# A change to a kernel

A Trainium2 kernel in raw Bass. Each change is traced through the code before it is run; then its result is given, and at the end why.

## The inputs

The reference program's inputs, by name, type and shape:

~~~text
x: float32 [100000, 128]
src: int32 [25000]
dst: int32 [25000]
edge_attr_50: float32 [25000, 50]
edge_weight: float32 [25000]
L0_gnn_W_n2m: float32 [128, 64]
L0_gnn_W_edge: float32 [50, 64]
L0_gnn_W_q: float32 [64, 64]
L0_gnn_b_q: float32 [64]
L0_gnn_W_k: float32 [64, 64]
L0_gnn_b_k: float32 [64]
L0_gnn_W_v: float32 [64, 64]
L0_gnn_b_v: float32 [64]
L0_gnn_W_e: float32 [64, 64]
L0_gnn_W_skip: float32 [64, 64]
L0_gnn_b_skip: float32 [64]
L0_gnn_W_beta: float32 [192, 1]
L0_gnn_W_m2n: float32 [64, 128]
L1_gnn_w1: float32 [128, 128]
L1_gnn_w2: float32 [128, 128]
L1_gnn_b: float32 [128]
~~~

## The kernel

This version passes the check below. Parts that the changes do not touch are left out, as marked.

~~~python
from contextlib import ExitStack
import concourse.bass as bass
from concourse import mybir
F32 = mybir.dt.float32
BF16 = mybir.dt.bfloat16
I32 = mybir.dt.int32
ALU = mybir.AluOpType
ACT = mybir.ActivationFunctionType
AX_X = mybir.AxisListType.X
P = 128
D = 128
DM = 64
R = 50
H = 4
C = DM // H
NJ = 4
GN = NJ * P
U = 4
EPS = 1e-5
TOP = 88.0
FAR = 1e38
LEAD = 60.0
NZ = 3
NP = 1
PADDED, FILLS, FILL_E, DROPS, R_O, DSTEPS, ROWS = range(1, 8)
QSCALE = 1.0 / C ** 0.5
def wait(eng, sem, value):
    if not (isinstance(value, int) and value <= 0):
        eng.wait_ge(sem, value)
def live(k, lag, n):
    return not isinstance(k, int) or 0 <= k - lag < n
def back(k, u, it, lag):
    return k - lag, (u - lag) % U, it + (u - lag) // U
def uses(n, slot):
    return -(-(n - slot) // U)
def run_steps(eng, n, lag, step):
    first, whole = max(1, -(-lag // U)), (n - 1) // U
    for k in range(first * U):
        step(k, k % U, k // U)
    with eng.Fori(first, whole) as it:
        for u in range(U):
            step(it * U + u, u, it)
    for k in range(whole * U, n + lag):
        step(k, k % U, k // U)
def all_steps(n, lag, step):
    for k in range(n + lag):
        step(k, k % U, k // U)
def gnn_kernel(nc, x, xT, src, dst, ea, eaT, ew, w_n2mT, w_edgeT, w_q, b_q, w_k, b_k, w_v, b_v,
               w_e, w_skip, b_skip, w_beta, w_m2n, w_1, w_2, b_1, out):
    N = x.shape[0]
    E = src.shape[1]
    T = -(-E // (P * U)) * U
    EP = P * T
    G = -(-N // (GN * U)) * U
    assert G == T and G * GN - N < GN and EP - E < T
    VLAST = T - (EP - E)
    T2 = T // 2
    T4 = T // NJ
    G1 = T2 // 2
    GC = G1 + 8
    E1 = 8
    UV = 12
    UZ = 10
    KQ = 2
    TC = T // 4
    SCANS = H + H * C
    h_tab = nc.dram_tensor("h_tab", (N, D), F32, kind="Internal").ap()
    h_two = nc.dram_tensor("h_two", (GC * GN, D), F32, kind="Internal").ap()
    hd_scr = nc.dram_tensor("hd_scr", (T2, P, 2 * D), F32, kind="Internal").ap()
    dst_tab = nc.dram_tensor("dst_s", (EP + 2, 1), I32, kind="Internal").ap()
    ea_s = nc.dram_tensor("ea_s", (EP, R), F32, kind="Internal").ap()
    ea_t = ea_s.rearrange("(p t) r -> p t r", p=P)
    eaT_s = nc.dram_tensor("eaT_s", (T2, R, 2 * P), F32, kind="Internal").ap()
    agg_scr = nc.dram_tensor("agg_scr", (EP, D), F32, kind="Internal").ap()
    agg_pt = agg_scr.rearrange("(p t) d -> p t d", p=P)
    src_tab = nc.dram_tensor("src_s", (E, 1), I32, kind="Internal").ap()
    ew_tab = nc.dram_tensor("ew_s", (E, 1), F32, kind="Internal").ap()
    dst_s, src_s, ew_s = (tab.rearrange("n a -> a n") for tab in (dst_tab, src_tab, ew_tab))
    with ExitStack() as ctx:
        def sb(name, shape, dt=F32):
            return ctx.enter_context(nc.sbuf_tensor(name, shape, dt))
        def sem(name):
            return ctx.enter_context(nc.semaphore(name))
        pt = ctx.enter_context(nc.psum_tensor("pt", [P, 2, 512], F32))
        pk = ctx.enter_context(nc.psum_tensor("pk", [P, 2, 512], F32))
        pd = ctx.enter_context(nc.psum_tensor("pd", [P, 2, NJ, 256], F32))
        pd_bank = pd[:, :, :, :].rearrange("p s (b j) n -> p s b (j n)", b=2)
# ... lines 88 to 91 left out
        val = sb("val", [P, H, C, T])
        alpha = sb("alpha", [P, H, T])
        scan_buf = sb("scan_buf", [P, H * (4 * T + 1)])
        def scan_part(first, n):
            return scan_buf[:, H * first:H * (first + n)].rearrange("p (h t) -> p h t", h=H)
        cexp = scan_part(0, T)
# ... lines 98 to 103 left out
        sidx = sb("sidx", [P, T], I32)
        ring_a = sb("ring_a", [P, U, D])
        ring_b = sb("ring_b", [P, U, D])
        pair = sb("pair", [P, 2, 2 * D])
        carg = pair[:, 0, 0:D]
        ea_in = sb("ea_in", [P, 1, R])
        q_sb = sb("q_sb", [P, 2, DM])
        prod = sb("prod", [P, 2, DM])
        own = sb("own", [P, 5 * D])
        o3 = own[:, 2 * D:4 * D].rearrange("p (i n) -> p i n", i=2)
        xg = sb("xg", [P, U, GN])
        hd_own = own[:, 0:2 * D]
        oT = [ring_b[:, 0, :], ring_b[:, 1, :], own[:, 4 * D:5 * D]]
        mloc = [own[:, 0:2 * (T + 1)].rearrange("p (h t) -> p h t", h=2), sb("mloc_b", [P, 2, T + 1])[:, :, :]]
        decay = own[:, 2 * (T + 1):2 * (T + 1) + H * TC].rearrange("p (h t) -> p h t", h=H)
        hd2 = [ring_a[:, 0:2, :].rearrange("p a f -> p (a f)"), ring_a[:, 2:4, :].rearrange("p a f -> p (a f)"),
               ring_b[:, 2:4, :].rearrange("p a f -> p (a f)"), hd_own]
        stats_b = sb("stats_b", [P, U, 2, 3])
        lv_b = sb("lv_b", [P, U, 2])
        rs_b = sb("rs_b", [P, U, 2])
        nb_b = sb("nb_b", [P, U, 2])
        xgT = scan_buf[:, 0:U * GN].rearrange("p (u n) -> p u n", u=U)
# ... lines 126 to 131 left out
        em = sb("em", [P, 2, NJ])
        ep = sb("ep", [P, 2, NJ])
# ... lines 134 to 138 left out
        def rs_of(ju, i):
            return rs[:, ju, i // 2, i % 2:i % 2 + 1]
        def nb_of(ju, i):
            return nb[:, ju, i // 2, i % 2:i % 2 + 1]
        def mean_of(ju, i):
            return stats[:, ju, i // 2, i % 2, 1:2]
        ident = sb("ident", [P, P])
# ... lines 146 to 149 left out
        r_o = sb("r_o", [P, 2, D + 1])
# ... lines 151 to 178 left out
        CH = EP // 8
# ... lines 180 to 208 left out
        fade = sb("fade", [P, 2 * H])
        carn = prod[:, :, :].rearrange("p a n -> p (a n)")[:, 0:DM + H]
        S = {n: sem(n) for n in (
            "w_in", "pad_in", "ea_cp", "ea_cp2", "z_cp", "edge_in", "setup", "ident", "wprod", "wcopy",
            "rows_in", "issued", "drop_in", "checked", "ordered",
            "g_all", "g_iota", "g_rank", "ranked", "g_one", "g_ea", "g_out", "g_back", "g_turn",
            "t_a", "xsT_a", "kv_a", "q_a", "v_a", "pr_a", "al_a",
            "mm_d1", "cl_d1", "em_d1", "ep_d1", "be_d1", "pre_d1", "bn_d1", "lv_d1", "rs_d1", "nb_d1", "na_d1",
            "piece_a", "log_a", "sc", "sc_pe", "sc_act",
            "os_b1", "t_b1", "oT_b1", "mm_b1", "cl_b1", "em_b1", "xb_b1", "ep_b1", "be_b1", "pre_b1", "bn_b1",
            "lv_b1", "rs_b1", "h_b1", "na_b1",
            "h_cp", "agg_b2", "run_b2", "skip_c", "agg_st", "x_in", "x_sc", "t_d2", "hT_d2", "mm_d2", "u_d2", "bn_d2", "lv_d2", "rs_d2", "out_d2", "na_d2",
            "t_c", "tc_c", "mm_c", "u_c", "bn_c", "lv_c", "rs_c", "z_c")}
        ring = {n: [sem(f"{n}{u}") for u in range(U)] for n in (
            "xsd_in", "xg_in", "xgT_in", "h_st",
            "hd_st", "h_sc", "hg_in", "z_st", "hd_in")}
        last = T // U * 16
        ring["ea_in"] = [sem(f"ea_in{i}") for i in range(2)]
        UG = 6
        hs_in = [sem(f"hs_in{i}") for i in range(UG)]
        n0 = N - GN
        def node0(g):
            return n0 if isinstance(g, int) and g == G - 1 else g * GN
        def rows_of(tab, g):
            b = node0(g)
            if isinstance(b, int):
                return tab[b:b + GN, :].rearrange("(p j) f -> p (j f)", j=NJ)
            return tab[bass.ds(b, GN), :].rearrange("(p j) f -> p (j f)", j=NJ)
        def store_group(eng, tab, st, j, ju):
            if isinstance(j, int) and j == G - 1:
                for q in range(U):
                    eng.wait_ge(ring[st][q], last - (16 if q == ju else 0))
            eng.dma_start(rows_of(tab, j), hout[ju]).then_inc(ring[st][ju], 16)
        val_row = val[:, :, :, :].rearrange("p h c t -> p (h c t)")
        hv_in = [sem(f"hv_in{i}") for i in range(UV)]
        z_sc = [sem(f"z_sc{i}") for i in range(UZ)]
        def z_rows(q):
            i = UV + q % UZ
            return val_row[:, i * GN:(i + 1) * GN]
        def h_rows(g):
            if g < G1:
                return xg[:, g % U, :]
            i = (g - G1) % UV
            return val_row[:, i * GN:(i + 1) * GN]
        def h_sem(g):
            return ring["hg_in"][g % U] if g < G1 else hv_in[(g - G1) % UV]
        def h_uses(g):
            return 16 * (g // U + 1) if g < G1 else 16 * ((g - G1) // UV + 1)
        def bank_of(g):
            return (g - G1 + 1) % 2 if g >= G1 else 0
        block = ctx.enter_context(nc.Block())
        @block.sync
        def _(sp):
            sp.wait_ge(S["setup"], PADDED)
            sp.dma_start(dst_s[0:1, 0:1], pad_i[0:1, P - 1:P]).then_inc(S["pad_in"], 16)
            sp.dma_start(dst_s[0:1, 1:E + 1], dst).then_inc(S["pad_in"], 16)
            sp.dma_start(dst_s[0:1, E + 1:EP + 2], pad_i[0:1, 0:EP + 1 - E]).then_inc(S["pad_in"], 16)
            sp.wait_ge(S["setup"], FILL_E)
            sp.dma_start(s_int[0:P - 1, :], src[0:1, 0:(P - 1) * T].rearrange("a (p t) -> (a p) t", t=T))\
                .then_inc(S["edge_in"], 16)
# ... lines 269 to 281 left out
            sp.wait_ge(S["setup"], R_O)
            sp.dma_start(r_o[DM:P, 1, :], r_o[0:DM, 0, :]).then_inc(S["rows_in"], 16)
            sp.wait_ge(S["ea_cp"], 16)
            sp.wait_ge(S["ordered"], 1)
            def step_a(k, u, it):
                j = k - 2
                if j >= 0 and j % 2 == 0:
                    if j == 2 * E1:
                        sp.wait_ge(S["ea_cp2"], 16)
                    wait(sp, S["kv_a"], j - 2)
                    sp.dma_start(pair[0:R, j // 2 % 2, :], eaT_s[j // 2, :, :]).then_inc(ring["ea_in"][j // 2 % 2], 16)
                if live(k, 0, T):
                    wait(sp, S["pre_d1"], k - U + 1)
                    sp.dma_start(xg[:, u, :], rows_of(x, k)).then_inc(ring["xg_in"][u], 16)
                    wait(sp, S["mm_d1"], k - U + 1)
                    sp.dma_start(xgT[:, u, :], xT[k, :, :]).then_inc(ring["xgT_in"][u], 16)
            all_steps(T, 2, step_a)
            for q in range(U):
                sp.wait_ge(ring["h_st"][q], last)
            def load_h(g):
                if U <= g < G1:
                    sp.wait_ge(S["u_d2"], g - U + 1)
                elif g >= G1 + UV:
                    sp.wait_ge(S["u_d2"], g - UV + 1)
                if g == G1:
                    sp.wait_ge(S["os_b1"], T2)
                if g == GC:
                    for q in range(U):
                        sp.wait_ge(ring["h_sc"][q], 32 * uses(T2, q))
                sp.dma_start(h_rows(g), rows_of(h_two if g < GC else h_tab, g)).then_inc(h_sem(g), 16)
            for g in range(GC):
                sp.dma_start(rows_of(h_two, g), rows_of(h_tab, g)).then_inc(S["h_cp"], 16)
            sp.wait_ge(S["h_cp"], 16 * GC)
            sp.wait_ge(S["mm_d1"], G)
            sp.wait_ge(S["pre_d1"], G)
# ... lines 317 to 328 left out
            for q in range(U):
                sp.wait_ge(ring["hd_st"][q], 16 * uses(T2, q))
            def store_agg(q):
                sp.wait_ge(S["run_b2"], NJ * q + NJ - 1)
                sp.dma_start(agg_pt[:, NJ * q:NJ * q + NJ, :], agg[:, NJ * q:NJ * q + NJ, :]).then_inc(S["agg_st"], 16)
# ... lines 334 to 350 left out
        def _(gp):
# ... lines 352 to 358 left out
            with gp.If(unsorted > 0):
# ... lines 360 to 404 left out
                with gp.Fori(0, T2) as q:
                    for i in range(2):
# ... lines 407 to 409 left out
                        gp.dma_start(eaT_s[bass.ds(q, 1), :, i * P:(i + 1) * P].rearrange("a r p -> p (a r)"),
                                     ea_in[:, 0, :], allow_slow_non_contiguous=True).then_inc(S["g_turn"], 16)
                        gp.wait_ge(S["g_turn"], q * 64 + (32 * i + 32))
                gp.wait_ge(S["g_back"], 7 * 16)
# ... lines 414 to 417 left out
                u = k % U
                if k >= U:
                    gp.wait_ge(S["t_a"], k - U + 1)
                gp.indirect_dma_start(out=ring_a[:, u, :], out_offset=None, in_=x[:, :],
                                      in_offset=bass.IndirectOffsetOnAxis(ap=gidx[:, k, 0:1], axis=0))\
                    .then_inc(ring["xsd_in"][u], 16)
                gp.indirect_dma_start(out=ring_b[:, u, :], out_offset=None, in_=x[:, :],
                                      in_offset=bass.IndirectOffsetOnAxis(ap=gidx[:, k, 1:2], axis=0))\
                    .then_inc(ring["xsd_in"][u], 16)
            for q in range(U):
                gp.wait_ge(ring["h_st"][q], last)
            gp.wait_ge(S["h_cp"], 16 * GC)
            for k in range(T2):
                u = k % U
                gp.wait_ge(S["h_b1"], k + 1)
                gp.wait_ge(S["na_b1"], k + 1)
                for i in range(2):
                    gp.indirect_dma_start(out=h_tab[:, :],
                                          out_offset=bass.IndirectOffsetOnAxis(ap=sidx[:, 2 * k + i:2 * k + i + 1], axis=0),
                                          in_=hd2[u][:, i * D:(i + 1) * D], in_offset=None, bounds_check=top_row,
                                          oob_is_err=False).then_inc(ring["h_sc"][u], 16)
            for q in range(U):
                gp.wait_ge(ring["h_sc"][q], 32 * uses(T2, q))
            gp.wait_ge(S["t_a"], T)
            gp.wait_ge(S["mm_b1"], T2)
            for q in range(U):
                gp.wait_ge(ring["hd_st"][q], 16 * uses(T2, q))
            for k in range(T):
                if k >= UG:
# ... lines 447 to 453 left out
            def scatter_quad(q):
                gp.wait_ge(S["z_c"], q + 1)
                for i in range(NJ):
                    k = NJ * q + i
                    gp.indirect_dma_start(out=out[:, :],
                                          out_offset=bass.IndirectOffsetOnAxis(ap=sidx[:, k:k + 1], axis=0),
                                          in_=z_rows(q)[:, i * D:(i + 1) * D], in_offset=None, bounds_check=top_row,
                                          oob_is_err=False).then_inc(z_sc[q % UZ], 16)
            for q in range(T4 - 4):
                scatter_quad(q)
            gp.wait_ge(S["agg_st"], 16 * T4)
            gp.indirect_dma_start(out=agg_x, out_offset=None, in_=agg_scr[:, :],
                                  in_offset=bass.IndirectOffsetOnAxis(ap=rows_x[:, 0:1], axis=0))\
                .then_inc(S["x_in"], 16)
            gp.indirect_dma_start(out=h_x, out_offset=None, in_=h_tab[:, :],
                                  in_offset=bass.IndirectOffsetOnAxis(ap=gidx[:, 0, 1:2], axis=0))\
                .then_inc(S["x_in"], 16)
            for q in range(T4 - 4, T4):
                scatter_quad(q)
            gp.wait_ge(S["sc"], 10)
            gp.indirect_dma_start(out=out[:, :],
                                  out_offset=bass.IndirectOffsetOnAxis(ap=rows_x[:, 1:2], axis=0),
                                  in_=z_x, in_offset=None, bounds_check=top_row, oob_is_err=False)\
                .then_inc(S["x_sc"], 16)
        @block.tensor
        def _(pe):
            pe.wait_ge(S["w_in"], 16 * 16)
            pe.matmul(pk[:, 0, 0:3 * DM], n2mT, kvq_w, start=True, stop=True).then_inc(S["wprod"], 1)
            pe.matmul(pk[0:R, 1, 0:DM], edgeT, e_w, start=True, stop=True).then_inc(S["wprod"], 1)
            pe.matmul(pt[0:DM, 0, 0:P], skip_w, n2mT, start=True, stop=True).then_inc(S["wprod"], 1)
            pe.wait_ge(S["wcopy"], 2)
            pe.matmul(pt[:, 1, 0:D + 1], wnsT, r_c[:, :], start=True, stop=True).then_inc(S["wprod"], 1)
            pe.matmul(pd[0:1, 0, 0, 0:D + 1], bskip, r_c[:, :], start=True, stop=True).then_inc(S["wprod"], 1)
            pe.wait_ge(S["wcopy"], 5)
            pe.wait_ge(S["rows_in"], 4 * 16)
            pe.wait_ge(S["ident"], 2)
            for k in range(T + 2):
                if k > 1:
# ... lines 492 to 502 left out
                if k < T:
# ... lines 504 to 509 left out
                    pe.transpose(pt[:, u % 2, 0:P], ring_b[:, u, :], ident[:, :])
                    pe.transpose(pt[:, u % 2, P:2 * P], ring_a[:, u, :], ident[:, :]).then_inc(S["t_a"], 1)
                    pe.wait_ge(ring["xgT_in"][u], 16 * (k // U + 1))
                    if k > 1:
                        pe.wait_ge(S["pre_d1"], k - 1)
                    for b in range(2):
                        pe.matmul(pd[:, u % 2, 2 * b:2 * b + 2, 0:D + 1], ones3[:, :], bias_x2,
                                  start=True, stop=False)
                        for j in (2 * b, 2 * b + 1):
                            mm = pe.matmul(pd[:, u % 2, j, 0:D + 1], xgT[:, u, j * P:(j + 1) * P], w_sx[:, 0:D + 1],
                                           start=False, stop=j % 2 == 1)
                    mm.then_inc(S["mm_d1"], 1)
            pe.wait_ge(S["sc"], 1)
            pe.transpose(pt[0:H, 0, 0:P], sum_a[:, 0:H], ident[:, :])
            pe.transpose(pt[0:H, 0, P:2 * P], sum_b[:, 0:H], ident[:, :]).then_inc(S["sc_pe"], 1)
            pe.wait_ge(S["sc"], 2)
            pe.transpose(pt[:, 1, 0:H], cumT[0:H, 0:P], ident[0:H, 0:H])
            pe.transpose(pt[:, 1, H:2 * H], cumT[0:H, 1:P + 1], ident[0:H, 0:H]).then_inc(S["sc_pe"], 1)
            pe.wait_ge(S["sc"], 4)
            pe.transpose(pt[0:DM + H, 0, 0:P], sum_a[:, 0:DM + H], ident[:, :])
            pe.transpose(pt[0:DM + H, 0, P:2 * P], sum_b[:, 0:DM + H], ident[:, :]).then_inc(S["sc_pe"], 1)
            pe.wait_ge(S["sc"], 5)
            pe.transpose(pt[:, 1, 0:DM + H], cumT[0:DM + H, 0:P], ident[0:DM + H, 0:DM + H]).then_inc(S["sc_pe"], 1)
            pe.wait_ge(S["sc"], 6)
            def b1_turn(k):
                pe.wait_ge(S["os_b1"], k + 1)
                if k > 0:
                    pe.wait_ge(S["oT_b1"], k)
                pe.transpose(pt[:, 1, 0:P], o3[:, k % 2, :], ident[:, :]).then_inc(S["t_b1"], 1)
            def b1_product(j):
                pe.wait_ge(S["oT_b1"], j + 1)
                if j > 1:
                    pe.wait_ge(S["pre_b1"], j - 1)
                for i in range(2):
                    o = pd_bank[:, j % 2, i, 0:2 * D + 1]
                    pe.matmul(o, ones3[:, :], bias3[:, 0:2 * D + 1], start=True, stop=False)
                    pe.matmul(o, xdT_all[:, 2 * j + i, :], w_sx[:, :], start=False, stop=False)
                    mm = pe.matmul(pd_bank[:, j % 2, i, 0:D + 1], oT[j % 3], r_o[:, i, :], start=False, stop=True)
                mm.then_inc(S["mm_b1"], 1)
            def d2_turn(g):
                pe.wait_ge(h_sem(g), h_uses(g))
                if g == G1:
                    pe.wait_ge(S["oT_b1"], T2)
                elif 0 < g <= G1 + 1:
                    pe.wait_ge(S["hT_d2"], g if g < G1 else g - 1)
                elif g > 0:
                    pe.wait_ge(S["hT_d2"], g - 1)
                for i in range(NJ):
                    mm = pe.transpose(pt[:, bank_of(g), i * P:(i + 1) * P], h_rows(g)[:, i * D:(i + 1) * D], ident[:, :])
                mm.then_inc(S["t_d2"], 1)
            def d2_product(g):
                pe.wait_ge(S["hT_d2"], g + 1)
                if g > 1:
                    pe.wait_ge(S["u_d2"], g - 1)
                pe.matmul(pk[:, g % 2, :].rearrange("p (j f) -> p j f", j=NJ), ones3[:, :], bias_z4,
                          start=True, stop=False)
                for i in range(NJ):
                    mm = pe.matmul(pk[:, g % 2, i * D:(i + 1) * D], xgT[:, g % 2, i * P:(i + 1) * P],
                                   w1_sb[:, :], start=False, stop=i == NJ - 1)
                mm.then_inc(S["mm_d2"], 1)
            b1_turn(0)
            b1_turn(1)
# ... lines 572 to 583 left out
            for k in range(T4 + 1):
                if k < T4:
# ... lines 586 to 592 left out
                    for i in range(NJ):
                        mm = pe.transpose(pd_bank[:, u, 1, i * P:(i + 1) * P], agg[:, NJ * k + i, :], ident[:, :])
                    mm.then_inc(S["t_c"], 1)
                if k > 0:
                    j = k - 1
# ... lines 598 to 601 left out
                        pe.wait_ge(S["u_d2"], G)
                    pe.matmul(pk[:, j % 2, :].rearrange("p (j f) -> p j f", j=NJ), ones3[:, :], bias_z4,
                              start=True, stop=False)
                    for i in range(NJ):
                        o = pk[:, j % 2, i * D:(i + 1) * D]
                        pe.matmul(o, xgT[:, j % 2, i * P:(i + 1) * P], w1_sb[:, :], start=False, stop=False)
                        mm = pe.matmul(o, xgT[:, 2 + j % 2, i * P:(i + 1) * P], w2_sb[:, :], start=False,
                                       stop=i == NJ - 1)
                    mm.then_inc(S["mm_c"], 1)
            pe.wait_ge(S["sc"], 7)
            pe.transpose(pt[:, 0, 0:P], run_a, ident[:, :])
            pe.transpose(pt[:, 0, P:2 * P], run_b, ident[:, :]).then_inc(S["sc_pe"], 1)
            pe.wait_ge(S["x_in"], 2 * 16)
            pe.transpose(pt[:, 1, 0:P], h_x, ident[:, :])
            pe.transpose(pt[:, 1, P:2 * P], agg_x, ident[:, :]).then_inc(S["sc_pe"], 1)
            pe.wait_ge(S["sc_act"], 6)
            pe.wait_ge(S["sc"], 8)
            pe.wait_ge(S["u_c"], T4)
            o = pk[:, 0, 0:D]
            pe.matmul(o, ones3[:, :], bias3[:, 2 * D + 1:3 * D + 1], start=True, stop=False)
            pe.matmul(o, hT_x, w1_sb[:, :], start=False, stop=False)
            pe.matmul(o, aggT_x, w2_sb[:, :], start=False, stop=False)
            pe.matmul(o, run_cumT[:, 0:P], w2_sb[:, :], start=False, stop=True).then_inc(S["sc_pe"], 1)
        def inv_std(act, spread, per, log_v, r, mv_sem, lv_sem, rs_sem, j):
            wait(act, mv_sem, j + 1)
            act.activation(log_v, spread, ACT.Ln, bias=eps_c[:, 0:1], scale=per).then_inc(lv_sem, 1)
            wait(act, lv_sem, j + 1)
            act.activation(r, log_v, ACT.Exp, scale=-0.5).then_inc(rs_sem, 1)
        def exp_minus(act, e, logit, sign, cl_sem, em_sem, j):
            act.activation(e, logit, ACT.Relu, bias=top_c[:, 0:1], scale=sign).then_inc(cl_sem, 1)
            wait(act, cl_sem, j + 1)
            act.activation(e, e, ACT.Exp, bias=top_c[:, 0:1], scale=-1.0).then_inc(em_sem, 1)
        eps_c = sb("eps_c", [P, 1])
        top_c = sb("top_c", [P, 1])
        @block.scalar
        def _(act):
# ... lines 638 to 663 left out
            def scale_rows(ju, n, first=0):
                for i in range(first, n):
                    ins = act.activation(hout[ju][:, i * D:(i + 1) * D], hpre[:, ju, i * D:(i + 1) * D],
                                         ACT.Identity, bias=nb_of(ju, i), scale=rs_of(ju, i))
                return ins
            act.wait_ge(S["z_cp"], 16)
            def chunk_exps(c):
                cols = slice(c * TC, (c + 1) * TC)
                act.wait_ge(S["log_a"], c + 1)
                act.activation(decay, decay, ACT.Exp)
                act.activation(alpha[:, :, cols], alpha[:, :, cols], ACT.Exp).then_inc(S["sc_act"], 1)
            def step_a(k, u, it):
# ... lines 676 to 707 left out
                if live(k, 1, T):
                    wait(act, S["lv_d1"], j + 1)
                    act.activation(rs[:, ju, :, :], lv[:, ju, :, :], ACT.Exp, scale=-0.5).then_inc(S["rs_d1"], 1)
                if live(k, 4, T):
                    g, gu, _ = back(k, u, it, 4)
                    wait(act, S["na_d1"], g + 1)
                    store_group(act, h_tab, "h_st", g, gu)
            all_steps(T, 4, step_a)
            chunk_exps(3)
            act.wait_ge(S["sc"], 3)
            act.activation(fade[:, :], fade[:, :], ACT.Exp)
            act.activation(cexp[:, :, :], cexp[:, :, :], ACT.Exp).then_inc(S["sc_act"], 1)
            def b1_evict(k):
                act.wait_ge(S["t_b1"], k + 1)
                if k > 2:
                    act.wait_ge(S["mm_b1"], k - 2)
                act.activation(oT[k % 3], pt[:, 1, 0:P], ACT.Copy).then_inc(S["oT_b1"], 1)
            def b1_gate(j):
                act.wait_ge(S["mm_b1"], j + 1)
                if j > 1:
                    act.wait_ge(S["pre_b1"], j - 1)
                exp_minus(act, em[:, j % 2, 0:2], pd_bank[:, j % 2, :, D], 1.0, S["cl_b1"], S["em_b1"], j)
                act.activation(pair[:, j % 2, :].rearrange("p (i f) -> p i f", i=2),
                               pd_bank[:, j % 2, :, D + 1:2 * D + 1], ACT.Copy).then_inc(S["xb_b1"], 1)
            def b1_rows(j):
                ju = j % U
                act.wait_ge(S["h_b1"], j + 1)
                if j >= U:
                    act.wait_ge(ring["h_sc"][ju], 32 * (j // U))
                    act.wait_ge(ring["hd_st"][ju], 16 * (j // U))
                for i in range(NP):
                    ins = act.activation(hd2[ju][:, i * D:(i + 1) * D], hpre_b[:, ju, i * D:(i + 1) * D],
                                         ACT.Identity, bias=nb_b[:, ju, i:i + 1], scale=rs_b[:, ju, i:i + 1])
                ins.then_inc(S["na_b1"], 1)
            def d2_evict(g):
                act.wait_ge(S["t_d2"], g + 1)
                if g > 1:
                    act.wait_ge(S["mm_d2"], g - 1)
                act.activation(xgT[:, g % 2, :], pt[:, bank_of(g), :], ACT.Copy).then_inc(S["hT_d2"], 1)
            def d2_rows(g):
                act.wait_ge(S["out_d2"], g + 1)
                if g >= U:
                    act.wait_ge(ring["z_st"][g % U], 16 * (g // U))
                scale_rows(g % U, NZ).then_inc(S["na_d2"], 1)
            def d2_store(g):
                act.wait_ge(S["na_d2"], g + 1)
                store_group(act, out, "z_st", g, g % U)
            def d2_spread(g):
                inv_std(act, stats[:, g % U, :, :, 2], 1.0 / D, lv[:, g % U, :, :], rs[:, g % U, :, :],
                        S["bn_d2"], S["lv_d2"], S["rs_d2"], g)
            act.wait_ge(S["sc"], 6)
            b1_evict(0)
            b1_evict(1)
            for s in range(T2 + 3):
                if s < T2:
                    b1_gate(s)
                if s + 2 < T2:
                    b1_evict(s + 2)
                if 0 <= s - 3:
                    b1_rows(s - 3)
# ... lines 768 to 780 left out
            def c_evict(k):
                u = k % 2
                act.wait_ge(S["t_c"], k + 1)
                if k > 1:
                    act.wait_ge(S["mm_c"], k - 1)
                else:
                    act.wait_ge(S["mm_d2"], G - 1 + k)
                act.activation(xgT[:, u, :], pd_bank[:, u, 0, :], ACT.Copy)
                act.activation(xgT[:, 2 + u, :], pd_bank[:, u, 1, :], ACT.Copy).then_inc(S["tc_c"], 1)
            def weigh_rows(t):
                act.wait_ge(hs_in[t % UG], 16 * (t // UG + 1))
                act.activation(agg[:, t, :], agg[:, t, :], ACT.Copy, scale=ew_t[:, t:t + 1]).then_inc(S["agg_b2"], 1)
            for g in range(G1, G + 5):
                if g < G:
# ... lines 795 to 810 left out
                    for t in range(NJ * (k + KQ), min(NJ * (k + KQ + 1), T)):
                        weigh_rows(t)
                if k > 0:
                    j = k - 1
                    inv_std(act, stats[:, j % U, :, :, 2], 1.0 / D, lv[:, j % U, :, :], rs[:, j % U, :, :],
                            S["bn_c"], S["lv_c"], S["rs_c"], j)
            act.wait_ge(S["sc_pe"], 6)
            act.activation(hT_x, pt[:, 1, 0:P], ACT.Copy)
            act.activation(aggT_x, pt[:, 1, P:2 * P], ACT.Copy).then_inc(S["sc_act"], 1)
            act.wait_ge(S["sc"], 9)
            act.activation(lv_x, stats_x[:, 0, 2:3], ACT.Ln, bias=eps_c[:, 0:1], scale=1.0 / D).then_inc(S["sc_act"], 1)
            act.wait_ge(S["sc_act"], 7)
            act.activation(rs_x, lv_x, ACT.Exp, scale=-0.5).then_inc(S["sc_act"], 1)
        @block.vector
        def _(dve):
            chain = [0]
            s_ch = sem("chain")
            def link(ins):
                chain[0] += 1
                ins.then_inc(s_ch, 1)
                dve.wait_ge(s_ch, chain[0])
# ... lines 832 to 916 left out
            def pair_stats(ju, pairs):
                for i in range(pairs):
                    two = hpre[:, ju, 2 * i * D:2 * (i + 1) * D].rearrange("p (j f) -> p f j", j=2)
                    ins = dve.bn_stats(stats[:, ju, i, :, :].rearrange("p j s -> p (j s)"), two)
                return ins
            def neg_mean(ju, pairs):
                return dve.scalar_tensor_tensor(out=nb[:, ju, 0:pairs, :], in0=stats[:, ju, 0:pairs, :, 1],
                                                scalar=-1.0, in1=rs[:, ju, 0:pairs, :], op0=ALU.mult, op1=ALU.mult)
            def normalise(to, pieces, ju, n, first=0):
                for i in range(first, n):
                    ins = dve.tensor_scalar(to(i), pieces(i), mean_of(ju, i), rs_of(ju, i),
                                            ALU.subtract, ALU.mult)
                return ins
            pieces = [0]
            def piece_done(ins):
                pieces[0] += 1
                ins.then_inc(S["piece_a"], 1)
            def last_piece():
                wait(dve, S["piece_a"], pieces[0])
            def local_max(c, h):
                m = mloc[h // 2]
                return dve.tensor_tensor_scan(m[:, h % 2, 1 + c * TC:1 + (c + 1) * TC], far[:, c * TC:(c + 1) * TC],
                                              alpha[:, h, c * TC:(c + 1) * TC],
                                              m[:, h % 2, c * TC:c * TC + 1] if c else -FAR, ALU.add, ALU.max)
            def below_max(c, two):
                a, b = c * TC, (c + 1) * TC
                al = alpha[:, 2 * two:2 * two + 2, a:b]
                dve.tensor_tensor(al, al, mloc[two][:, :, a + 1:b + 1], ALU.subtract)
                return dve.tensor_tensor(decay[:, 2 * two:2 * two + 2, :], mloc[two][:, :, a:b],
                                         mloc[two][:, :, a + 1:b + 1], ALU.subtract)
            def cut_runs(c):
                return dve.tensor_tensor(decay, decay, far[:, c * TC:(c + 1) * TC].rearrange("p (a t) -> p a t", a=1)
                                         .to_broadcast([P, H, TC]), ALU.add)
            def weigh(c, i, n):
                h, q = i // n, i % n
                w = C // n
                vh = val[:, h, q * w:(q + 1) * w, c * TC:(c + 1) * TC]
                return dve.tensor_tensor(vh, vh, alpha[:, h, c * TC:(c + 1) * TC].rearrange("p (a t) -> p a t", a=1)
                                         .to_broadcast([P, w, TC]), ALU.mult)
            def run_scan(c, i):
                a, b = c * TC, (c + 1) * TC
                h = i if i < H else (i - H) // C
                row = alpha[:, h, :] if i < H else val[:, h, (i - H) % C, :]
                return dve.tensor_tensor_scan(row[:, a:b], decay[:, h, :], row[:, a:b],
                                              row[:, a - 1:a] if c else 0.0, ALU.mult, ALU.add)
# ... lines 962 to 1030 left out
            dve.tensor_copy(sum_b[:, 0:H], pfar[:, T - 1:T].to_broadcast([P, H])).then_inc(S["sc"], 1)
# ... lines 1032 to 1055 left out
            dve.tensor_tensor(cexp[:, :, :], pfar[:, :].rearrange("p (a t) -> p a t", a=1).to_broadcast([P, H, T]),
                              cexp[:, :, :], ALU.subtract).then_inc(S["sc"], 1)
            for i in range(SCANS):
                ins = run_scan(3, i)
# ... lines 1060 to 1065 left out
            dve.tensor_copy(sum_b[:, 0:DM].rearrange("p (h c) -> p h c", h=H), keep4.to_broadcast([P, H, C]))
            dve.tensor_copy(sum_b[:, DM:DM + H], fade[:, H:2 * H]).then_inc(S["sc"], 1)
            dve.memset(cumT[0:DM + H, 0:1], 0.0)
            dve.wait_ge(S["sc_pe"], 3)
            link(dve.tensor_copy(keepT[0:DM + H, :], pt[0:DM + H, 0, P:2 * P]))
            dve.tensor_tensor_scan(cumT[0:DM + H, 1:P + 1], keepT[0:DM + H, :], pt[0:DM + H, 0, 0:P], 0.0,
                                   ALU.mult, ALU.add).then_inc(S["sc"], 1)
            for q in range(U):
                dve.wait_ge(ring["h_st"][q], last)
            dve.wait_ge(S["sc_pe"], 4)
            link(dve.tensor_copy(carn[:, :], pt[:, 1, 0:DM + H]))
            for h in range(H):
                ins = dve.scalar_tensor_tensor(out=alpha[:, h, :], in0=cexp[:, h, :], scalar=carn[:, DM + h:DM + h + 1],
                                               in1=alpha[:, h, :], op0=ALU.mult, op1=ALU.add)
            link(ins)
            dve.reciprocal(alpha[:, :, :], alpha[:, :, :])
            for h in range(H):
                for c in range(C):
                    ins = dve.scalar_tensor_tensor(out=val[:, h, c, :], in0=cexp[:, h, :],
                                                   scalar=carn[:, h * C + c:h * C + c + 1], in1=val[:, h, c, :],
                                                   op0=ALU.mult, op1=ALU.add)
            ins.then_inc(S["sc"], 1)
            dve.wait_ge(S["sc"], 6)
            dve.tensor_tensor_scan(psame[:, :], same[:, :], same[:, :], 1.0, ALU.min, ALU.min)
            def b1_gather_o(k):
                if k > 1:
                    dve.wait_ge(S["t_b1"], k - 1)
                dve.tensor_tensor(o3[:, k % 2, :].rearrange("p (i h c) -> p h c i", i=2, h=H),
                                  val[:, :, :, 2 * k:2 * k + 2],
                                  alpha[:, :, 2 * k:2 * k + 2].rearrange("p h (a i) -> p h a i", a=1)
                                  .to_broadcast([P, H, C, 2]), ALU.mult).then_inc(S["os_b1"], 1)
            def b1_mix(j):
                ju = j % U
                dve.wait_ge(S["em_b1"], j + 1)
                dve.tensor_scalar(ep[:, j % 2, 0:2], em[:, j % 2, 0:2], 1.0, None, ALU.add).then_inc(S["ep_b1"], 1)
                dve.wait_ge(S["ep_b1"], j + 1)
                dve.reciprocal(beta[:, j % 2, 0:2], ep[:, j % 2, 0:2]).then_inc(S["be_b1"], 1)
                dve.wait_ge(S["xb_b1"], j + 1)
                if j >= U:
                    dve.wait_ge(S["h_b1"], j - U + 1)
                    dve.wait_ge(S["na_b1"], j - U + 1)
                dve.wait_ge(S["be_b1"], j + 1)
                for i in range(2):
                    ins = dve.scalar_tensor_tensor(out=hpre_b[:, ju, i * D:(i + 1) * D], in0=pd_bank[:, j % 2, i, 0:D],
                                                   scalar=beta[:, j % 2, i:i + 1],
                                                   in1=pair[:, j % 2, i * D:(i + 1) * D], op0=ALU.mult, op1=ALU.add)
                ins.then_inc(S["pre_b1"], 1)
                dve.wait_ge(S["pre_b1"], j + 1)
                dve.bn_stats(stats_b[:, ju, :, :].rearrange("p j s -> p (j s)"),
                             hpre_b[:, ju, :].rearrange("p (j f) -> p f j", j=2)).then_inc(S["bn_b1"], 1)
            def b1_rows(j):
                ju = j % U
                dve.wait_ge(S["rs_b1"], j + 1)
                dve.scalar_tensor_tensor(out=nb_b[:, ju, :], in0=stats_b[:, ju, :, 1], scalar=-1.0, in1=rs_b[:, ju, :],
                                         op0=ALU.mult, op1=ALU.mult)
                if j >= U:
                    dve.wait_ge(ring["h_sc"][ju], 32 * (j // U))
                    dve.wait_ge(ring["hd_st"][ju], 16 * (j // U))
                for i in range(NP, 2):
                    ins = dve.tensor_scalar(hd2[ju][:, i * D:(i + 1) * D], hpre_b[:, ju, i * D:(i + 1) * D],
                                            stats_b[:, ju, i, 1:2], rs_b[:, ju, i:i + 1], ALU.subtract, ALU.mult)
                ins.then_inc(S["h_b1"], 1)
            def run_sum(t):
                dve.wait_ge(S["agg_b2"], t + 1)
                if t > 1:
                    dve.wait_ge(S["run_b2"], t - 1)
                if t > 0:
                    dve.scalar_tensor_tensor(out=agg[:, t, :], in0=agg[:, t - 1, :], scalar=same[:, t:t + 1],
                                             in1=agg[:, t, :], op0=ALU.mult, op1=ALU.add).then_inc(S["run_b2"], 1)
            def d2_relu(j):
                ju = j % U
                if j >= U:
                    dve.wait_ge(S["out_d2"], j - U + 1)
                    dve.wait_ge(S["na_d2"], j - U + 1)
                dve.wait_ge(S["mm_d2"], j + 1)
                dve.wait_ge(h_sem(j), h_uses(j))
                dve.scalar_tensor_tensor(out=hpre[:, ju, :], in0=pk[:, j % 2, :], scalar=0.0, in1=h_rows(j),
                                         op0=ALU.max, op1=ALU.add).then_inc(S["u_d2"], 1)
            def d2_rows(g):
                gu = g % U
                dve.wait_ge(S["rs_d2"], g + 1)
                neg_mean(gu, NJ // 2)
                if g >= U:
                    dve.wait_ge(ring["z_st"][gu], 16 * (g // U))
                normalise(lambda i: hout[gu][:, i * D:(i + 1) * D],
                          lambda i: hpre[:, gu, i * D:(i + 1) * D], gu, NJ, NZ).then_inc(S["out_d2"], 1)
            def d2_stats(j):
                dve.wait_ge(S["u_d2"], j + 1)
                pair_stats(j % U, NJ // 2).then_inc(S["bn_d2"], 1)
            for s in range(3):
                b1_gather_o(s)
            for s in range(T2 + 2):
                if s + 3 < T2:
                    b1_gather_o(s + 3)
                if 0 <= s - 1 < T2:
                    b1_mix(s - 1)
                if 0 <= s - 2:
                    b1_rows(s - 2)
                g = s // 2
                if s < T2 and s % 2 == 0 and g >= 2:
                    d2_stats(g - 2)
                elif s < T2 and s % 2 == 1:
                    if g >= 1:
# ... lines 1169 to 1172 left out
            def skip_heads():
                for q in range(U):
                    dve.wait_ge(ring["h_sc"][q], 32 * uses(T2, q))
                dve.wait_ge(S["ident"], 3)
                dve.reduce_sum(at_x[:, 0:1], psame[:, :], AX_X)
                dve.tensor_copy(ind[:, T - 1:T], psame[:, T - 1:T])
# ... lines 1179 to 1202 left out
            for k in range(T4 + 1):
                if k < T4:
# ... lines 1205 to 1211 left out
                    dve.scalar_tensor_tensor(out=hpre[:, ku, :], in0=pk[:, k % 2, :], scalar=0.0, in1=xg[:, ku, :],
                                             op0=ALU.max, op1=ALU.add).then_inc(S["u_c"], 1)
                    for t in range(NJ * (k + KQ), min(NJ * (k + KQ + 1), T)):
                        run_sum(t)
# ... lines 1216 to 1224 left out
                if k == T4 - KQ:
                    dve.wait_ge(S["run_b2"], T - 1)
                    dve.tensor_copy(run_a, agg[:, T - 1, :])
                    dve.tensor_copy(run_b, psame[:, T - 1:T].to_broadcast([P, D])).then_inc(S["sc"], 1)
            dve.wait_ge(S["sc_pe"], 5)
            dve.memset(run_cumT[:, 0:1], 0.0)
            link(dve.tensor_copy(run_keepT, pt[:, 0, P:2 * P]))
            dve.tensor_tensor_scan(run_cumT[:, 1:P + 1], run_keepT, pt[:, 0, 0:P], 0.0, ALU.mult, ALU.add)\
                .then_inc(S["sc"], 1)
            dve.wait_ge(S["sc_pe"], 7)
            link(dve.scalar_tensor_tensor(out=u_x, in0=pk[:, 0, 0:D], scalar=0.0, in1=h_x, op0=ALU.max, op1=ALU.add))
            dve.bn_stats(stats_x[:, :, :].rearrange("p j s -> p (j s)"),
                         u_x.rearrange("p (f j) -> p f j", j=1).to_broadcast([P, D, 2])).then_inc(S["sc"], 1)
            dve.wait_ge(S["sc"], 9)
            dve.wait_ge(S["sc_act"], 8)
            dve.tensor_scalar(z_x, u_x, stats_x[:, 0, 1:2], rs_x[:, 0:1], ALU.subtract, ALU.mult).then_inc(S["sc"], 1)
_OUT = ((100000, 128), "float32")
def kernel(**inputs):
    import numpy as _np
    import concourse.bacc as _bacc
    from concourse import mybir as _mybir
    from concourse.bass_utils import run_bass_kernel_spmd as _run
    a = {k: _np.ascontiguousarray(v) for k, v in inputs.items()}
# ... lines 1248 to 1268 left out
    args = {k: nc.dram_tensor(f"in_{k}", v.shape, _mybir.dt.from_np(v.dtype), kind="ExternalInput").ap()
            for k, v in arrays.items()}
    out = nc.dram_tensor("out_z", _OUT[0], _mybir.dt.from_np(_np.dtype(_OUT[1])), kind="ExternalOutput").ap()
# ... lines 1272 to 1275 left out
~~~

## The check

Each version is built for the chip and then run in the instruction-level simulator with its race detector on. The run must end, and the outputs must be finite and agree with the reference within bounds. A version can fail by a data race, a semaphore race, a deadlock, NaN or inf, wrong values, a read of memory that it has not written, or a refusal by the build. The simulator fills memory that was never written with NaN and refuses most reads of bytes that still belong to an earlier tile.

## Change 1, to the kernel above

~~~diff
--- before.py
+++ after.py
@@ -18,6 +18,7 @@
 U = 4
 EPS = 1e-5
 TOP = 88.0
+CAP = 1e38
 FAR = 1e38
 LEAD = 60.0
 NZ = 3
@@ -60,6 +61,7 @@
     GC = G1 + 8
     E1 = 8
     UV = 12
+    HD = 2
     UZ = 10
     KQ = 2
     TC = T // 4
@@ -110,10 +112,12 @@
         q_sb = sb("q_sb", [P, 2, DM])
         prod = sb("prod", [P, 2, DM])
         own = sb("own", [P, 5 * D])
-        o3 = own[:, 2 * D:4 * D].rearrange("p (i n) -> p i n", i=2)
         xg = sb("xg", [P, U, GN])
         hd_own = own[:, 0:2 * D]
-        oT = [ring_b[:, 0, :], ring_b[:, 1, :], own[:, 4 * D:5 * D]]
+        o_two = [ring_b[:, 0:2, :].rearrange("p a f -> p (a f)"), own[:, 2 * D:4 * D]]
+        o_rows = val[:, :, :, :].rearrange("p h c t -> p (h c) t")
+        def oT(k):
+            return o_two[k // 2 % 2][k % 2 * DM:(k % 2 + 1) * DM, :]
         mloc = [own[:, 0:2 * (T + 1)].rearrange("p (h t) -> p h t", h=2), sb("mloc_b", [P, 2, T + 1])[:, :, :]]
         decay = own[:, 2 * (T + 1):2 * (T + 1) + H * TC].rearrange("p (h t) -> p h t", h=H)
         hd2 = [ring_a[:, 0:2, :].rearrange("p a f -> p (a f)"), ring_a[:, 2:4, :].rearrange("p a f -> p (a f)"),
@@ -215,7 +219,7 @@
             "t_a", "xsT_a", "kv_a", "q_a", "v_a", "pr_a", "al_a",
             "mm_d1", "cl_d1", "em_d1", "ep_d1", "be_d1", "pre_d1", "bn_d1", "lv_d1", "rs_d1", "nb_d1", "na_d1",
             "piece_a", "log_a", "sc", "sc_pe", "sc_act",
-            "os_b1", "t_b1", "oT_b1", "mm_b1", "cl_b1", "em_b1", "xb_b1", "ep_b1", "be_b1", "pre_b1", "bn_b1",
+            "scaled", "t_b1", "oT_b1", "mm_b1", "em_b1", "xb_b1", "ep_b1", "be_b1", "pre_b1", "bn_b1",
             "lv_b1", "rs_b1", "h_b1", "na_b1",
             "h_cp", "agg_b2", "run_b2", "skip_c", "agg_st", "x_in", "x_sc", "t_d2", "hT_d2", "mm_d2", "u_d2", "bn_d2", "lv_d2", "rs_d2", "out_d2", "na_d2",
             "t_c", "tc_c", "mm_c", "u_c", "bn_c", "lv_c", "rs_c", "z_c")}
@@ -256,6 +260,9 @@
             return 16 * (g // U + 1) if g < G1 else 16 * ((g - G1) // UV + 1)
         def bank_of(g):
             return (g - G1 + 1) % 2 if g >= G1 else 0
+        def over_sum(eng, h):
+            return eng.tensor_tensor(val[:, h, :, :], val[:, h, :, :],
+                                     alpha[:, h, :].rearrange("p (a t) -> p a t", a=1).to_broadcast([P, C, T]), ALU.mult)
         block = ctx.enter_context(nc.Block())
         @block.sync
         def _(sp):
@@ -304,7 +311,7 @@
                 elif g >= G1 + UV:
                     sp.wait_ge(S["u_d2"], g - UV + 1)
                 if g == G1:
-                    sp.wait_ge(S["os_b1"], T2)
+                    sp.wait_ge(S["t_b1"], T2)
                 if g == GC:
                     for q in range(U):
                         sp.wait_ge(ring["h_sc"][q], 32 * uses(T2, q))
@@ -424,6 +431,9 @@
                 gp.indirect_dma_start(out=ring_b[:, u, :], out_offset=None, in_=x[:, :],
                                       in_offset=bass.IndirectOffsetOnAxis(ap=gidx[:, k, 1:2], axis=0))\
                     .then_inc(ring["xsd_in"][u], 16)
+            gp.wait_ge(S["sc"], 6)
+            for h in range(HD, H):
+                over_sum(gp, h).then_inc(S["scaled"], 1)
             for q in range(U):
                 gp.wait_ge(ring["h_st"][q], last)
             gp.wait_ge(S["h_cp"], 16 * GC)
@@ -470,7 +480,7 @@
                 .then_inc(S["x_in"], 16)
             for q in range(T4 - 4, T4):
                 scatter_quad(q)
-            gp.wait_ge(S["sc"], 10)
+            gp.wait_ge(S["sc"], 11)
             gp.indirect_dma_start(out=out[:, :],
                                   out_offset=bass.IndirectOffsetOnAxis(ap=rows_x[:, 1:2], axis=0),
                                   in_=z_x, in_offset=None, bounds_check=top_row, oob_is_err=False)\
@@ -530,12 +540,13 @@
             pe.transpose(pt[0:DM + H, 0, P:2 * P], sum_b[:, 0:DM + H], ident[:, :]).then_inc(S["sc_pe"], 1)
             pe.wait_ge(S["sc"], 5)
             pe.transpose(pt[:, 1, 0:DM + H], cumT[0:DM + H, 0:P], ident[0:DM + H, 0:DM + H]).then_inc(S["sc_pe"], 1)
-            pe.wait_ge(S["sc"], 6)
+            pe.wait_ge(S["sc"], 7)
             def b1_turn(k):
-                pe.wait_ge(S["os_b1"], k + 1)
                 if k > 0:
                     pe.wait_ge(S["oT_b1"], k)
-                pe.transpose(pt[:, 1, 0:P], o3[:, k % 2, :], ident[:, :]).then_inc(S["t_b1"], 1)
+                for i in range(2):
+                    mm = pe.transpose(pt[0:DM, 1, i * P:(i + 1) * P], o_rows[:, :, 2 * k + i], ident[:, :])
+                mm.then_inc(S["t_b1"], 1)
             def b1_product(j):
                 pe.wait_ge(S["oT_b1"], j + 1)
                 if j > 1:
@@ -544,7 +555,7 @@
                     o = pd_bank[:, j % 2, i, 0:2 * D + 1]
                     pe.matmul(o, ones3[:, :], bias3[:, 0:2 * D + 1], start=True, stop=False)
                     pe.matmul(o, xdT_all[:, 2 * j + i, :], w_sx[:, :], start=False, stop=False)
-                    mm = pe.matmul(pd_bank[:, j % 2, i, 0:D + 1], oT[j % 3], r_o[:, i, :], start=False, stop=True)
+                    mm = pe.matmul(pd_bank[:, j % 2, i, 0:D + 1], oT(j)[:, i * P:(i + 1) * P], r_o[j % 2 * DM:(j % 2 + 1) * DM, j % 2, :], start=False, stop=True)
                 mm.then_inc(S["mm_b1"], 1)
             def d2_turn(g):
                 pe.wait_ge(h_sem(g), h_uses(g))
@@ -608,14 +619,14 @@
                         mm = pe.matmul(o, xgT[:, 2 + j % 2, i * P:(i + 1) * P], w2_sb[:, :], start=False,
                                        stop=i == NJ - 1)
                     mm.then_inc(S["mm_c"], 1)
-            pe.wait_ge(S["sc"], 7)
+            pe.wait_ge(S["sc"], 8)
             pe.transpose(pt[:, 0, 0:P], run_a, ident[:, :])
             pe.transpose(pt[:, 0, P:2 * P], run_b, ident[:, :]).then_inc(S["sc_pe"], 1)
             pe.wait_ge(S["x_in"], 2 * 16)
             pe.transpose(pt[:, 1, 0:P], h_x, ident[:, :])
             pe.transpose(pt[:, 1, P:2 * P], agg_x, ident[:, :]).then_inc(S["sc_pe"], 1)
             pe.wait_ge(S["sc_act"], 6)
-            pe.wait_ge(S["sc"], 8)
+            pe.wait_ge(S["sc"], 9)
             pe.wait_ge(S["u_c"], T4)
             o = pk[:, 0, 0:D]
             pe.matmul(o, ones3[:, :], bias3[:, 2 * D + 1:3 * D + 1], start=True, stop=False)
@@ -719,14 +730,14 @@
             act.activation(cexp[:, :, :], cexp[:, :, :], ACT.Exp).then_inc(S["sc_act"], 1)
             def b1_evict(k):
                 act.wait_ge(S["t_b1"], k + 1)
-                if k > 2:
-                    act.wait_ge(S["mm_b1"], k - 2)
-                act.activation(oT[k % 3], pt[:, 1, 0:P], ACT.Copy).then_inc(S["oT_b1"], 1)
+                if k > 3:
+                    act.wait_ge(S["mm_b1"], k - 3)
+                act.activation(oT(k), pt[0:DM, 1, 0:2 * P], ACT.Copy).then_inc(S["oT_b1"], 1)
             def b1_gate(j):
                 act.wait_ge(S["mm_b1"], j + 1)
                 if j > 1:
                     act.wait_ge(S["pre_b1"], j - 1)
-                exp_minus(act, em[:, j % 2, 0:2], pd_bank[:, j % 2, :, D], 1.0, S["cl_b1"], S["em_b1"], j)
+                act.activation(em[:, j % 2, 0:2], pd_bank[:, j % 2, :, D], ACT.Exp).then_inc(S["em_b1"], 1)
                 act.activation(pair[:, j % 2, :].rearrange("p (i f) -> p i f", i=2),
                                pd_bank[:, j % 2, :, D + 1:2 * D + 1], ACT.Copy).then_inc(S["xb_b1"], 1)
             def b1_rows(j):
@@ -755,7 +766,7 @@
             def d2_spread(g):
                 inv_std(act, stats[:, g % U, :, :, 2], 1.0 / D, lv[:, g % U, :, :], rs[:, g % U, :, :],
                         S["bn_d2"], S["lv_d2"], S["rs_d2"], g)
-            act.wait_ge(S["sc"], 6)
+            act.wait_ge(S["sc"], 7)
             b1_evict(0)
             b1_evict(1)
             for s in range(T2 + 3):
@@ -817,7 +828,7 @@
             act.wait_ge(S["sc_pe"], 6)
             act.activation(hT_x, pt[:, 1, 0:P], ACT.Copy)
             act.activation(aggT_x, pt[:, 1, P:2 * P], ACT.Copy).then_inc(S["sc_act"], 1)
-            act.wait_ge(S["sc"], 9)
+            act.wait_ge(S["sc"], 10)
             act.activation(lv_x, stats_x[:, 0, 2:3], ACT.Ln, bias=eps_c[:, 0:1], scale=1.0 / D).then_inc(S["sc_act"], 1)
             act.wait_ge(S["sc_act"], 7)
             act.activation(rs_x, lv_x, ACT.Exp, scale=-0.5).then_inc(S["sc_act"], 1)
@@ -1078,26 +1089,25 @@
                 ins = dve.scalar_tensor_tensor(out=alpha[:, h, :], in0=cexp[:, h, :], scalar=carn[:, DM + h:DM + h + 1],
                                                in1=alpha[:, h, :], op0=ALU.mult, op1=ALU.add)
             link(ins)
-            dve.reciprocal(alpha[:, :, :], alpha[:, :, :])
+            dve.reciprocal(alpha[:, :, :], alpha[:, :, :]).then_inc(S["sc"], 1)
+            dve.wait_ge(S["sc"], 6)
+            link(dve.tensor_tensor(cexp[:, :, :], cexp[:, :, :], alpha[:, :, :], ALU.mult))
             for h in range(H):
+                if h < HD:
+                    link(over_sum(dve, h))
+                else:
+                    dve.wait_ge(S["scaled"], h - HD + 1)
                 for c in range(C):
                     ins = dve.scalar_tensor_tensor(out=val[:, h, c, :], in0=cexp[:, h, :],
                                                    scalar=carn[:, h * C + c:h * C + c + 1], in1=val[:, h, c, :],
                                                    op0=ALU.mult, op1=ALU.add)
             ins.then_inc(S["sc"], 1)
-            dve.wait_ge(S["sc"], 6)
+            dve.wait_ge(S["sc"], 7)
             dve.tensor_tensor_scan(psame[:, :], same[:, :], same[:, :], 1.0, ALU.min, ALU.min)
-            def b1_gather_o(k):
-                if k > 1:
-                    dve.wait_ge(S["t_b1"], k - 1)
-                dve.tensor_tensor(o3[:, k % 2, :].rearrange("p (i h c) -> p h c i", i=2, h=H),
-                                  val[:, :, :, 2 * k:2 * k + 2],
-                                  alpha[:, :, 2 * k:2 * k + 2].rearrange("p h (a i) -> p h a i", a=1)
-                                  .to_broadcast([P, H, C, 2]), ALU.mult).then_inc(S["os_b1"], 1)
             def b1_mix(j):
                 ju = j % U
                 dve.wait_ge(S["em_b1"], j + 1)
-                dve.tensor_scalar(ep[:, j % 2, 0:2], em[:, j % 2, 0:2], 1.0, None, ALU.add).then_inc(S["ep_b1"], 1)
+                dve.tensor_scalar(ep[:, j % 2, 0:2], em[:, j % 2, 0:2], CAP, 1.0, ALU.min, ALU.add).then_inc(S["ep_b1"], 1)
                 dve.wait_ge(S["ep_b1"], j + 1)
                 dve.reciprocal(beta[:, j % 2, 0:2], ep[:, j % 2, 0:2]).then_inc(S["be_b1"], 1)
                 dve.wait_ge(S["xb_b1"], j + 1)
@@ -1152,11 +1162,7 @@
             def d2_stats(j):
                 dve.wait_ge(S["u_d2"], j + 1)
                 pair_stats(j % U, NJ // 2).then_inc(S["bn_d2"], 1)
-            for s in range(3):
-                b1_gather_o(s)
             for s in range(T2 + 2):
-                if s + 3 < T2:
-                    b1_gather_o(s + 3)
                 if 0 <= s - 1 < T2:
                     b1_mix(s - 1)
                 if 0 <= s - 2:
@@ -1235,7 +1241,7 @@
             link(dve.scalar_tensor_tensor(out=u_x, in0=pk[:, 0, 0:D], scalar=0.0, in1=h_x, op0=ALU.max, op1=ALU.add))
             dve.bn_stats(stats_x[:, :, :].rearrange("p j s -> p (j s)"),
                          u_x.rearrange("p (f j) -> p f j", j=1).to_broadcast([P, D, 2])).then_inc(S["sc"], 1)
-            dve.wait_ge(S["sc"], 9)
+            dve.wait_ge(S["sc"], 10)
             dve.wait_ge(S["sc_act"], 8)
             dve.tensor_scalar(z_x, u_x, stats_x[:, 0, 1:2], rs_x[:, 0:1], ALU.subtract, ALU.mult).then_inc(S["sc"], 1)
 _OUT = ((100000, 128), "float32")
~~~

### Trace

1. The diff, hunk by hunk.
   - `CAP = 1e38` and `HD = 2` are new constants.
   - `o3` and the three-entry list `oT` go. `o_two` (ring_b slots 0:2, and `own[:, 2D:4D]`), `o_rows` (a view of `val`) and the function `oT(k)` (64 partitions by 256 columns) replace them.
   - Semaphores `os_b1` and `cl_b1` go; `scaled` is new.
   - `over_sum(eng, h)` multiplies `val[:, h]` by `alpha[:, h]` in place.
   - sync: `load_h` at G1 waits on `t_b1` instead of `os_b1`.
   - gpsimd: waits `sc` 6, then runs `over_sum` for heads 2 and 3; the last `sc` wait moves from 10 to 11.
   - tensor: `sc` waits go up by one; `b1_turn` does two transposes out of `val`; `b1_product` contracts over 64 partitions.
   - scalar: `b1_evict` has four slots; `b1_gate` uses one Exp in place of `exp_minus`; `sc` waits go up by one.
   - vector: the reciprocal increments `sc`; `cexp` is scaled; heads are scaled; `b1_gather_o` goes; `b1_mix` adds a min with CAP; the final `sc` wait goes up by one.

2. Semaphore `sc`. The vector engine's increments from the cumT scan on are: 5 cumT scan, 6 reciprocal, 7 last val update, 8 `run_b` copy, 9 run_cumT scan, 10 bn_stats, 11 z_x. The waits are tensor 5, 7, 8, 9; scalar 7, 10; vector 6, 7, 10; gpsimd 6, 11. Each names the same event as before, and the new 6 names the reciprocal. The printed numbering is consistent.

3. Can gpsimd's new wait on `sc` 6 lock? It stands after all 2T gathers have been issued. The vector engine reaches 6 through `h_st` (stores issued by scalar) and `sc_pe` 4 (tensor), neither of which needs later gpsimd work. Vector then waits `scaled` 1 and 2, which gpsimd posts straight after 6. No cycle appears.

4. Do gpsimd and vector collide in `val`? Vector scales heads 0 and 1 itself, with `link(over_sum(dve, h))`, and touches head 2 only after `dve.wait_ge(S["scaled"], h - HD + 1)` = 1, head 3 after 2. Both engines only read `alpha` then. The vector scans that wrote `val` precede the reciprocal on the strict-FIFO vector queue, and its increment is what gpsimd waits for. All gpsimd operands lie in SBUF, so the Trainium skill's ban on PSUM access is not touched. `cexp` is rewritten under `link` before the scalar_tensor_tensor instructions read it.

5. The algebra of the scaling: the old o was (val + cexp·carn)·r. The new one is val·r + (cexp·r)·carn. These agree up to rounding.

6. `b1_turn`: `o_rows[:, :, 2*k + i]` is [128, 64] with step T, and the output is `pt[0:DM, 1, i*P:(i+1)*P]`, [64, 128]. Columns 0:256 take 1 KiB of a 2 KiB bank. For k = 0, `sc` 7 covers both val and vector's earlier read of bank 1. For k > 0, `wait_ge(S["oT_b1"], k)` covers the eviction of the previous contents. The last turn, k = T2-1, reads columns T-2 and T-1 of `val`, in range.

7. Slots of `oT`: k = 0 is ring_b partitions 0:64, k = 1 ring_b 64:128, k = 2 own 0:64, k = 3 own 64:128, and k = 4 returns to the first. Eviction 4 waits `mm_b1` >= 1, so product 0 is done; eviction 50 waits 47, so product 46, the slot's last user, is done. `own[:, 256:512]` held part of `decay`, whose scans finished before `sc` 7. hd2 uses own 0:256 and ring_b 2:4, disjoint.

8. `b1_product`: for even j, lhsT on partitions 0:64 meets `r_o[0:64, 0, :]`. For odd j, partitions 64:128 meet `r_o[64:128, 1, :]`, which sync copies from `r_o[0:DM, 0, :]`; tensor's `rows_in` wait of 64 precedes. Start partitions 0 and 64 match, and the rows (h c) have the same order as the old half blocks. Both i slices are right.

9. The DMA into `val` at g = G1 waits `t_b1` T2, so every transpose has read `val`; the vector and gpsimd writes preceded those through `sc` 7. That closes the reuse.

10. The gate. Old line: `exp_minus(act, em[...], pd_bank[:, j % 2, :, D], 1.0, ...)`. Inside, e = relu(sign·logit + 88), then exp(-e + 88). With sign 1.0 and logit = 2: e = 90, result exp(-2). With logit = -2: e = 86, result exp(2). So `em` was exp(-logit), limited at exp(88). Then beta = 1/(em + 1) was sigmoid(logit).
    The new line is `act.activation(em[:, j % 2, 0:2], pd_bank[:, j % 2, :, D], ACT.Exp)`. The Trainium skill gives ACTIVATE as func(scale·in + bias), and no scale is passed here, though `inv_std` passes `scale=-0.5` when it wants a negative exponent. At logit = 2 this gives exp(2), and beta becomes 1/(1 + exp(2)) = sigmoid(-logit).

11. Is the sign of column D turned somewhere else? Column D is the sum of `bias3`, `w_sx` and `r_o` products. The diff changes no line that fills those, and the d1 phase uses the same `w_sx[:, 0:D + 1]`. Steps 5 to 8 show o itself keeps its sign. The vector line is now `min CAP, add 1.0`, followed by `reciprocal`, which turns nothing. `hpre_b = pd·beta + pair` is unchanged as well. So nothing compensates, and beta is replaced by 1 - beta on every b1 row.

12. Effect: for logit 1, beta goes from 0.73 to 0.27. The mix changes in direction, and the normalisation afterwards does not cancel that. Those rows are scattered into `h_tab` and then reach `out`. The values stay finite: an Exp above range is held by CAP = 1e38, and 1/1e38 is harmless. The removed `cl_b1` wait only ordered the two steps of `exp_minus`; `em` still waits on `pre_b1` j-1 before reuse.

13. Weighing: the ordering, slots, banks and operand shapes close on printed lines. The lost negation in `b1_gate` is certain on every schedule and nothing raises an error for it, so the run should end with finite outputs that miss the reference. The remaining doubt is whether logits are so near zero that the bound hides it. Hidden parts of the d2 and c phases are not judged. Forecast: wrong values.

Verdict before the run: it gives wrong values (chance of passing: 5 in 100).

### Result

The version produced NaN or inf.

~~~text
NonfiniteError: dt.float32@pd_set+128:[[2048, 128], [512, 2]]_acted has 231 nonfinite elements, 90.234375%
~~~

## Trying a fix

The message describes an activation result over 128 partitions of row 2048 and two elements 512 apart, starting at 128. That matches `pd_bank[:, j % 2, :, D]` in slot 0, so the instruction is the bare Exp in `b1_gate`. Of its 256 results, 231 (90.234%) are not finite; finite logits above about 88.7 would give that. Step 10 names the lost sign, but step 12 relies on CAP, which acts only in `b1_mix`, after the Exp has already written its result. The old `exp_minus` computed exp(-max(logit, -88)), which cannot overflow. A repair has to supply both the minus and the ceiling before the exponential. `scale=-1.0` alone would still overflow at logits below about -88.7, so the clamped call and `cl_b1` return.

~~~diff
--- before.py
+++ after.py
@@ -220,5 +220,5 @@
             "mm_d1", "cl_d1", "em_d1", "ep_d1", "be_d1", "pre_d1", "bn_d1", "lv_d1", "rs_d1", "nb_d1", "na_d1",
             "piece_a", "log_a", "sc", "sc_pe", "sc_act",
-            "scaled", "t_b1", "oT_b1", "mm_b1", "em_b1", "xb_b1", "ep_b1", "be_b1", "pre_b1", "bn_b1",
+            "scaled", "t_b1", "oT_b1", "mm_b1", "cl_b1", "em_b1", "xb_b1", "ep_b1", "be_b1", "pre_b1", "bn_b1",
             "lv_b1", "rs_b1", "h_b1", "na_b1",
             "h_cp", "agg_b2", "run_b2", "skip_c", "agg_st", "x_in", "x_sc", "t_d2", "hT_d2", "mm_d2", "u_d2", "bn_d2", "lv_d2", "rs_d2", "out_d2", "na_d2",
@@ -738,5 +738,5 @@
                 if j > 1:
                     act.wait_ge(S["pre_b1"], j - 1)
-                act.activation(em[:, j % 2, 0:2], pd_bank[:, j % 2, :, D], ACT.Exp).then_inc(S["em_b1"], 1)
+                exp_minus(act, em[:, j % 2, 0:2], pd_bank[:, j % 2, :, D], 1.0, S["cl_b1"], S["em_b1"], j)
                 act.activation(pair[:, j % 2, :].rearrange("p (i f) -> p i f", i=2),
                                pd_bank[:, j % 2, :, D + 1:2 * D + 1], ACT.Copy).then_inc(S["xb_b1"], 1)
~~~

The Relu step holds the final exponent at or below 88, so `em` is at most about 1.65e38 and finite, and the sign is that of the passing kernel. CAP then changes only a gate that is already near zero. `cl_b1` adds one semaphore, back to the original total. The remaining risk is a fault hidden so far in the head scaling, the 64-partition products or left-out aliases. The printed ordering of those parts closes, so a pass is likely. Chance of passing: 77 in 100.

The patched version passed the check.

The run confirms that the restored `exp_minus` line, with `cl_b1`, cures the fault; it was not run on a chip. It gives up the single-Exp gate; the head scaling and the wider transposes stay. "A repair has to supply both the minus and the ceiling" is not shown: no message shows a logit below about -88.7, and `scale=-1.0` alone was not run. The CAP min in `b1_mix` is now unneeded.

## Why change 1 failed

The rule comes from the check and its message: an activation result that is NaN or inf fails, even if a later instruction would bound it. The patched version puts the same column through Relu without a stop, so the column holds no NaN or +inf, and the nonfinite results came from Exp overflowing on logits above about 88.7. Before the change, `exp_minus` bounded the exponent ahead of the Exp and sent large positive logits to 0.

A second rule concerns the sign: `b1_mix` forms 1/(1 + em), which is sigmoid(l) only if em is exp(-l).

A chip would be harmed too (not run): by the Trainium skill's `func(scale * in + bias)` with no scale given, beta becomes sigmoid(-l), near 0 where it should be near 1. The inf itself the cap would likely have absorbed.

The trace in hindsight. Step 12 went wrong: "an Exp above range is held by CAP = 1e38". It took a bound in a later vector instruction as protection for the ScalarE result before it, though the check lists NaN or inf as a failure of its own. The removed `TOP` clamp and the new `CAP` both signalled that large logits were expected, though their size is not printed.

The same step calls 1/1e38 harmless; 1e-38 lies just below the smallest normal fp32, a point it left unexamined. Step 13 says of the lost negation that "nothing raises an error for it". That would hold with the clamp kept, but without the clamp it is false: the missing minus sent the large positive logits into the Exp as they were. So step 13 wrongly concluded that the run should end with finite outputs, and forecast wrong values.

Steps 10 and 11 are right about the lost sign, a real second fault in the same line whose wrong values the earlier stop hid. What they missed is that it also feeds the overflow: exp(-l) of a logit above 88.7 would have been near 0. The count 50 - 3 = 47 in step 7 holds.

To carry over. When a clamp before an Exp is replaced by a bound on its result, check whether the Exp's own output can overflow, since this check rejects inf on the way, and check that the sign the old helper applied is still applied.
